# A change to a kernel

A Trainium2 kernel in raw Bass. Each change is traced through the code before it is run; then its result is given, and at the end why.

## The inputs

From the reference program:

~~~python
kernel_name = 'mk_hybrid_d1_jaxref_r8_73b810'
~~~

The reference program's inputs, by name, type and shape:

~~~text
L0_attn_a_x: float32 [8, 512, 128]
L0_attn_a_in_proj_w: float32 [4, 384, 128]
L0_attn_a_in_proj_b: float32 [4, 384]
L0_attn_a_out_proj_w: float32 [4, 128, 128]
L0_attn_a_out_proj_b: float32 [4, 128]
L0_attn_a_ffn1_w: float32 [4, 512, 128]
L0_attn_a_ffn1_b: float32 [4, 512]
L0_attn_a_ffn2_w: float32 [4, 128, 512]
L0_attn_a_ffn2_b: float32 [4, 128]
L0_attn_a_ln1_w: float32 [4, 128]
L0_attn_a_ln1_b: float32 [4, 128]
L0_attn_a_ln2_w: float32 [4, 128]
L0_attn_a_ln2_b: float32 [4, 128]
L0_attn_a_final_w: float32 [128]
L0_attn_a_final_b: float32 [128]
L0_attn_b_W_q: float32 [128, 128]
L0_attn_b_W_k: float32 [128, 128]
L0_attn_b_W_v: float32 [128, 128]
L0_attn_b_W_o: float32 [128, 128]
L0_ffn_centroids: float32 [8, 128]
L0_ffn_Wp: float32 [128, 128]
L0_ffn_bp: float32 [128]
L0_ffn_W1: float32 [8, 128, 512]
L0_ffn_b1: float32 [8, 512]
L0_ffn_W2: float32 [8, 512, 128]
L0_ffn_b2: float32 [8, 128]
~~~

## The kernel

This version passes the check below. Parts that the changes do not touch are left out, as marked.

~~~python
import math
from contextlib import ExitStack
import numpy as np
import concourse.bass as bass
from concourse import mybir
F32 = mybir.dt.float32
BF16 = mybir.dt.bfloat16
ALU = mybir.AluOpType
ACT = mybir.ActivationFunctionType
AX = mybir.AxisListType
P = 128
D = 128
T = 512
TT = T // P
JOBS = 8
H, HD = 16, 8
LAYERS = 4
FT = 4
E = 8
EPS = 1e-5
NEG = -3.0e38
# ... lines 22 to 32 stand in the diff
CHUNKS = PAIRS * CPP
CPQ = 2 * CPP
HCOLS = 1536
PCOLS = 1280
SKEW = 2 * CPP
# ... lines 38 to 44 left out
CAPS = tuple(n * T for n in STREAMS)
GTILES = tuple((2 * n + E * (TILE - 1)) // TILE for n in CAPS)
GROWS = tuple(E * n + (k - 2 * n // TILE) * TILE for n, k in zip(CAPS, GTILES))
GBASE = (0, GROWS[0])
ETILES = sum(GTILES)
WN = 2 * FT * P + FT + D
DEEP = 6
CLEAR = N_ALIBI * H * T // D
# ... lines 53 to 57 left out
def hybrid_kernel(nc, x, apack, fpack, final, bpack, mpack, b2e, w1e, w2e,
                  alibi, rope, out, part_scr):
    ctx = ExitStack()
    with ctx:
# ... lines 62 to 66 left out
        ident = sb("ident", [P, P])
        ident_b = sb("ident_b", [P, P], BF16)
        mask_a = sb("mask_a", [P, P], BF16)
        mask_b = sb("mask_b", [P, P], BF16)
        half = sb("half", [P, TT])
# ... lines 72 to 84 left out
        xnT = sb("xnT", [P, T])
        xnT2 = sb("xnT2", [P, T])
        qk = sb("qk", [P, 2, T])
        resid = sb("resid", [P, 2, T])
        rtmp = sb("rtmp", [P, 2, T])
        parts = sb("parts", [P, 2, NPART, T], BF16)
        QS = [sb(f"QS{i}", [P, H, T], BF16) for i in range(2)]
        KS = [sb(f"KS{i}", [P, H, T], BF16) for i in range(2)]
        V = [sb(f"V{i}", [P, TT, H, HD + 1]) for i in range(4)]
        big = sb("big", [P, 12288])
        Pq = [big[:, n * 4 * HCOLS:(n + 1) * 4 * HCOLS].rearrange("p (h c) -> p h c", h=4) for n in range(2)]
# ... lines 96 to 109 left out
        mx = sb("mx", [P, H, 10])
# ... lines 111 to 113 left out
        mT = sb("mT", [NPART * H, T], BF16)
        spare = sb("spare", [P, 4])
        OT = sb("OT", [P, QUADS, T])
# ... lines 117 to 137 left out
        before = sb("before", [P, E + 1, E])
# ... lines 139 to 150 left out
        e_pack = nc.dram_tensor("e_pack", [E, P, WN], F32, kind="Internal").ap()
        y_rows = nc.dram_tensor("y_rows", [sum(GROWS), D], F32, kind="Internal").ap()
        bank = [ctx.enter_context(nc.psum_tensor(f"bank{i}", [P, T], F32)) for i in range(8)]
        bankA, bankB = bank[0:3], bank[3:5]
        bankPV, bankF, bankR = bank[5], bank[6], bank[7]
# ... lines 156 to 160 left out
        const_zero = sem("const_zero")
        pv_clear = sem("pv_clear")
        load_const = sem("load_const")
        alibi_loaded = [sem(f"alibi_loaded{n}") for n in range(2)]
        alibi_cleared = sem("alibi_cleared")
# ... lines 166 to 192 left out
        stack_loaded = [sem(f"stack_loaded{g}") for g in range(QUADS)]
        a_ready = sem("a_ready")
        a_used = sem("a_used")
# ... lines 196 to 199 left out
        m_loaded = sem("m_loaded")
# ... lines 201 to 223 left out
        ey_added = sem("ey_added")
# ... lines 225 to 244 left out
        cproj_pow = sem("cproj_pow")
# ... lines 246 to 256 left out
        class Chain:
# ... lines 258 to 265 left out
            def end(self):
# ... lines 267 to 269 left out
                return buf[:, J * TT:(J + 1) * TT, :]
            return buf[:, bass.ds(J * TT, TT), :]
        def tile1(buf, J, t):
            if isinstance(J, int):
                return buf[:, J * TT + t, :]
# ... lines 275 to 280 stand in the diff
        def position(b, i, pos, jobs, job_a, job_b, extras):
            ja, ca = divmod((i + 1) * CHUNKS + pos + SKEW, CHUNKS)
            for what, rel, at in extras:
                if at == (pos, 0) and 0 <= i + rel < jobs:
                    what(b, i + rel)
# ... lines 286 to 292 left out
        def order(encoder, rope, tile, finish):
            for n in range(-2 * CHUNKS, ENC * CHUNKS):
                encoder(n // CHUNKS, n % CHUNKS)
            tiles_order(0, lambda n: encoder(ENC + n // CHUNKS, n % CHUNKS), tile, finish,
                        lambda n: rope(-2 + n // CHUNKS, n % CHUNKS))
            for n in range(-2 * CHUNKS + 2 * GTILES[1] - HEAD_LAG, JOBS * CHUNKS):
                rope(n // CHUNKS, n % CHUNKS)
            tiles_order(1, lambda n: rope(JOBS + n // CHUNKS, n % CHUNKS), tile, finish, None)
        def tiles_order(round_, tail, tile, finish, head):
            p = 0
            for h in range(2 * ETILES):
                while p < min(2 * CHUNKS, TAIL_LEAD + TAIL_RATE * h):
# ... lines 305 to 308 left out
                if q >= 0:
                    finish(round_, q)
                    if head and q >= HEAD_LAG:
                        head(q - HEAD_LAG)
# ... lines 313 to 326 left out
        def slot_loads(round_, k):
            return round_ * len(range(k, ETILES, DEEP))
# ... lines 329 to 339 left out
        def _(pe):
            mm = nc.tensor.matmul
# ... lines 342 to 356 left out
            def route_project(S):
                pe.wait_ge(rxnT_ready, S + 1)
                mm(bankT[S // JOBS][:], mp_sb[:, MP_WP:MP_WP + D], xnT2[:], start=True, stop=True).then_inc(xp_ready, 1)
            def route_dots(S):
                pe.wait_ge(cproj_ready, 1)
                pe.wait_ge(xpT_ready, 2 * (S + 1))
                bk, sq = bankT[S // JOBS], sqT[S // JOBS]
                for t in range(TT):
                    mm(bk[:, t * 16:t * 16 + E], xpT[:, t * P:(t + 1) * P], cproj[:], start=True, stop=True)
                    last = mm(bk[:, t * 16 + E:t * 16 + E + 1], sq[:, t * P:(t + 1) * P], ones[:, 0:1],
                              start=True, stop=True)
                last.then_inc(r_ready, 1)
            def route_ranks(S):
# ... lines 370 to 376 left out
                first = first_of_group(S)
                ranks = bankR[:, 0:TT * E].rearrange("p (t e) -> p t e", t=TT)
                mm(ranks, lower_b[:], sel_b[:], start=True, stop=False)
                for d in range(1, TT):
                    last = mm(ranks[:, d:TT, :], ones_b[:], sel_b[:, 0:TT - d, :], start=False,
                              stop=(first and d == TT - 1))
                if not first:
                    for t in range(TT):
                        last = mm(ranks[:, t, :], ones_b[:], selsum_b[:, (S - 1) % 2, :], start=False, stop=(t == TT - 1))
                if last_of_group(S):
                    last = mm(bankR[:, 64:64 + E], ones_b[:], selsum_b[:, S % 2, :], start=True, stop=True)
                last.then_inc(rank_made, 1)
            def attention(base, jobs, rope_job):
                def xt(b, j):
# ... lines 391 to 394 left out
                    elif j == 1:
                        pe.wait_ge(v_ready, b + 1)
                    transposes(xn_ready, ln_index(b, j), xt_ready)
                def project(b, j, k):
# ... lines 399 to 404 left out
                    mm(bankF[:], ap_sb[:, k * D:(k + 1) * D], xnT[:], start=True, stop=True).then_inc(proj_ready, 1)
                def project_rope(b, j, k):
# ... lines 407 to 410 left out
                    mm(bankF[:], bp_sb[:, k * D:(k + 1) * D], xnT[:], start=True, stop=True).then_inc(rproj_ready, 1)
                def project_v(b, j):
                    if rope_job:
                        pe.wait_ge(rproj_used, ROPE_EACH * (j + 1))
                        wv = bp_sb[:, 4 * D:5 * D]
                    else:
                        pe.wait_ge(qk_ready, 2 * (b + j) + 2)
                        wv = ap_sb[:, 2 * D:3 * D]
                    for t in range(TT):
# ... lines 420 to 452 stand in the diff
                    last = mm(blocks, ident_b[:], mask_b[:].unsqueeze(1).broadcast_to([P, 2 if k in (1, 3, 4) else 1, P]),
                              start=False, stop=True)
                    last.then_inc(b_ready, 1)
                def pv(b, j, g, tiles_of_keys):
                    if tiles_of_keys[0] == 0:
                        pe.wait_ge(exp_done, CHUNKS * (b + j) + CPQ * (g + 1))
                        if g == 0:
                            pe.wait_ge(v_ready, b + j + 1)
                        if j > 0 or g > 0:
# ... lines 462 to 468 stand in the diff
                        last.then_inc(pv_done, 1)
                def ot_transposes(b, j, t):
                    if t == 0:
                        pe.wait_ge(ot_done, QUADS * (b + j + 1))
                        if rope_job and j > 0:
                            pe.wait_ge(slots_ready, JOBS + j)
                            if last_of_group(j - 1):
                                pe.wait_ge(table_step, 12 * group(JOBS + j - 1) + 1)
                        if j > 0:
# ... lines 478 to 485 stand in the diff
                    for t in range(TT):
                        last = nc.tensor.transpose(bankR[:, t * P:(t + 1) * P], attn[:, t, :], ident[:])
                    last.then_inc(attnT_made, 1)
                def out_project(b, j):
                    pe.wait_ge(attnT_ready, b + j + 1)
# ... lines 491 to 493 left out
                    for t in range(TT):
                        last = mm(bankR[:, t * D:(t + 1) * D], attnT[:, t * P:(t + 1) * P], wo, start=True, stop=True)
                    last.then_inc(o_ready, 1)
                def max_transposes(b, j):
# ... lines 498 to 502 left out
                    for t in range(TT):
                        last = nc.tensor.transpose(mT_ps[:, t * P:(t + 1) * P],
                                                   mparts[:, t, :], ident_b[:])
# ... lines 506 to 510 left out
                def ffn_up(b, j, ft):
# ... lines 512 to 515 left out
                    mm(bankG[ft][:], fp_sb[:, FP_W1 + ft * P:FP_W1 + (ft + 1) * P], xnT[:],
                       start=True, stop=True).then_inc(h_ready, 1)
                def ffn_down(b, j, t):
# ... lines 519 to 524 left out
                    for ft in range(FT):
                        last = mm(bankR[:, t * D:(t + 1) * D], fhT[:, ft, t * P:(t + 1) * P],
# ... lines 527 to 541 left out
                for g, rel, at in ((3, -1, ((1, 1), (2, 1), (3, 1))), (0, 0, ((14, 1), (18, 1), (19, 1))), (1, 0, second),
                                   (2, 0, ((32, 1), (33, 1), (34, 1)))):
                    for n, kts in enumerate(((0,), (1,), (2, 3))):
# ... lines 545 to 558 left out
            def rows_to_columns(round_, i):
                n = round_ * ETILES + i
                pe.wait_ge(w_loaded[i % DEEP], 2 * 16 * (slot_loads(round_, i % DEEP) + i // DEEP + 1))
                if i == 0:
                    jobs = ENC + round_ * JOBS
                    pe.wait_ge(a_used, CHUNKS * jobs)
                    pe.wait_ge(exp_done, CHUNKS * jobs)
# ... lines 566 to 578 left out
            def down(round_, i):
                n = round_ * ETILES + i
                pe.wait_ge(egelu_done, FT * (n + 1))
                if n >= 2:
                    pe.wait_ge(ey_added, n - 1)
                for h in range(2):
                    for ft in range(FT):
                        last = mm(bankY[n % 2][:, h * D:(h + 1) * D], hT[n % 2][:, ft, h * P:(h + 1) * P],
                                  W2[i % DEEP][:, ft, :], start=(ft == 0), stop=(ft == FT - 1))
                last.then_inc(ey_ready, 1)
            def tile(round_, i, half_tile):
                if half_tile == 0:
# ... lines 591 to 593 left out
                    if i + 1 < ETILES:
                        rows_to_columns(round_, i + 1)
                else:
                    if i >= 1:
                        down(round_, i - 1)
                    if i == ETILES - 1:
# ... lines 600 to 604 left out
            mm(bankR[:, 0:E], ones_square, cn[:, 0, :], start=True, stop=True).then_inc(c_made, 1)
            order(attention(0, ENC, False), attention(ENC, JOBS, True), tile, lambda round_, q: None)
        @block.scalar
        def _(act):
# ... lines 609 to 612 left out
            def route_squares(S):
                act.wait_ge(xp_ready, S + 1)
                bk = bankT[S // JOBS]
                A(xpT, bk[:], ACT.Identity, bias=mp_sb[:, MP_BP:MP_BP + 1]).then_inc(xpT_ready, 1)
                A(sqT[S // JOBS], bk[:], ACT.Square, bias=mp_sb[:, MP_BP:MP_BP + 1]).then_inc(xpT_ready, 1)
            def attention(base, jobs, rope_job):
# ... lines 619 to 627 left out
                def evac_qk(b, j, k):
                    if k == 0 and j % 4 == 0:
                        A(bqs[:], ap_sb[:, AP_COL + 2:AP_COL + 3], ACT.Copy, scale=1.0 / math.sqrt(HD)).then_inc(bqs_ready, 4)
# ... lines 631 to 634 left out
                    if k == 0:
                        A(qk[:, 0, :], bankF[:], ACT.Identity, bias=bqs[:], scale=1.0 / math.sqrt(HD)).then_inc(qk_ready, 1)
# ... lines 637 to 639 left out
                def exps(b, j, c):
                    pair, k = divmod(c, CPP)
                    g = pair // 2
                    if c % CPQ == 0 and (j > 0 or g >= 2):
                        act.wait_ge(pv_done, QUADS * (b + j) + g - 1)
                    if c == 0 and j == 0 and rope_job:
                        for n in range(3):
# ... lines 647 to 658 stand in the diff
                    act.wait_ge(pv_done, QUADS * (b + j) + g + 1)
                    if g == 0 and j > 0:
                        act.wait_ge(otT_ready, TT * (b + j))
                    A(OT[:, g, :], bankPV[:], ACT.Copy).then_inc(ot_done, 1)
                def evac_attn(b, j):
                    act.wait_ge(attnT_made, b + j + 1)
                    A(attnT[:], bankR[:], ACT.Copy).then_inc(attnT_ready, 1)
# ... lines 666 to 669 left out
                extras += [(lambda b, j, g=g, at=at: evac_ot(b, j, g), 0, (at, 1)) for g, at in enumerate((20, 26 if rope_job else 30, 35))]
# ... lines 671 to 694 left out
            def columns(round_, i):
                n = round_ * ETILES + i
                if i == 0:
                    act.wait_ge(pv_done, QUADS * (ENC + round_ * JOBS))
                act.wait_ge(ex_ready, n + 1)
                A(xcols[n % 2], bankX[:, 0:TILE], ACT.Copy).then_inc(exT_ready, 1)
            def tile(round_, i, half_tile):
                n = round_ * ETILES + i
                if half_tile:
                    if i + 1 < ETILES:
# ... lines 705 to 717 left out
        def _(dve):
# ... lines 719 to 730 left out
            def ln_apply(n, J, power=rstd_ready, done=xn_ready, in_place=False):
                dve.wait_ge(power, n + 1)
                for t in range(TT):
                    row = tile1(xs, J, t)
# ... lines 735 to 747 left out
            def final_apply(M):
                dve.wait_ge(rrstd_ready, 2 * M + 1)
                for t in range(TT):
                    row = xs[:, M * TT + t, :]
                    last = v.tensor_scalar(row, row, rmv[:, t, 0:1], rrstd[:, t:t + 1], ALU.subtract, ALU.mult)
                last.then_inc(rfin_step, 1)
            def expert_apply(S, n):
                M = S % JOBS
# ... lines 756 to 770 left out
            def distances(S):
                ch = Chain(dve, route_step, S, 18)
                dve.wait_ge(r_ready, S + 1)
                bk = bankT[S // JOBS]
# ... lines 775 to 844 left out
            def places(S):
# ... lines 846 to 849 left out
                if last_of_group(S):
                    v.tensor_copy(tab[:, 0, 0:E], bankR[:, 64:64 + E]).then_inc(table_step, 1)
# ... lines 852 to 886 left out
            def route_layernorm(S):
                M = S % JOBS
# ... lines 889 to 899 left out
            def combine(S):
                M = S % JOBS
                dve.wait_ge(y_gathered[S % 2], 16 * 2 * TT * (S // 2 + 1))
                for k in range(2):
                    for t in range(TT):
                        row = xs[:, M * TT + t, :]
# ... lines 906 to 925 left out
            def attention(base, jobs, rope_job):
# ... lines 927 to 970 left out
                def take_v(b, j):
                    dve.wait_ge(proj_ready, (3 * ENC + j + 1) if rope_job else 3 * (b + j) + 3)
                    dst = V[j % 4][:, :, :, 0:HD]
                    src = bankF[:].rearrange("p (t h d) -> p t h d", t=TT, h=H)
                    if j >= 4:
                        dve.wait_ge(pv_done, QUADS * (b + j - 3))
                    if rope_job:
                        v.tensor_copy(dst, src).then_inc(v_ready, 1)
                    else:
                        bias = ap_sb[:, AP_BV:AP_BV + D].rearrange("p (h d) -> p h d", h=H)
# ... lines 981 to 995 stand in the diff
                    ch = Chain(dve, max_step, b + j, 4)
                    dve.wait_ge(a_used, CHUNKS * (b + j + 1))
                    for t, (lo, n) in enumerate([(7, 1), (8, 2), (4, 3), (0, 4)]):
                        last = v.tensor_reduce(mneg[:, t, :], mx[:, :, lo:lo + n], axis=AX.X, op=ALU.max, negate=True)
# ... lines 1000 to 1002 left out
                    ch.link(v.tensor_copy(mparts[:, :, 0 * H:1 * H], mneg[:]))
                    ch.link(v.tensor_tensor(mres[:], mneg[:], mparts[:, :, 0 * H:1 * H], ALU.subtract))
                    ch.link(v.tensor_copy(mparts[:, :, 1 * H:2 * H], mres[:]))
                    ch.end()
                    v.tensor_tensor(mparts[:, :, 2 * H:3 * H], mres[:], mparts[:, :, 1 * H:2 * H],
                                    ALU.subtract).then_inc(mparts_ready, 1)
# ... lines 1009 to 1015 stand in the diff
                    heads = bankR[:].rearrange("p (h c) -> p h c", h=H)
                    ch = Chain(dve, norm_step, TT * (b + j) + t, 1)
                    ch.link(v.reciprocal(rl[:], heads[:, :, HD]))
                    ch.end()
                    if t == 0 and j > 0:
                        dve.wait_ge(attnT_made, b + j)
                    v.tensor_tensor(attn[:, t, :].rearrange("p (h d) -> p h d", h=H), heads[:, :, 0:HD],
                                    rl[:].unsqueeze(2).broadcast_to([P, H, HD]), ALU.mult).then_inc(norm_done, 1)
                def add_x(b, j):
                    dve.wait_ge(o_ready, b + j + 1)
                    rows = tiles(xs, stream(b, j))
                    o = bankR[:].rearrange("p (t d) -> p t d", t=TT)
                    v.tensor_tensor(rows, rows, o, ALU.add).then_inc(x_added, 1)
                    dve.wait_ge(x_added, 2 * (b + j) + 1)
                    if rope_job:
                        v.tensor_copy(spare[:, 0:1], half[:, 0:1]).then_inc(x_added, 1)
                    else:
                        bo = fp_sb[:, FP_BO:FP_BO + D].unsqueeze(1).broadcast_to([P, TT, D])
                        v.tensor_tensor(rows, rows, bo, ALU.add).then_inc(x_added, 1)
# ... lines 1035 to 1039 left out
                def ffn_add(b, j):
                    dve.wait_ge(y_ready, b + j + 1)
                    rows = tiles(xs, stream(b, j))
                    y = bankR[:].rearrange("p (t d) -> p t d", t=TT)
                    v.tensor_tensor(rows, rows, y, ALU.add).then_inc(f_added, 1)
                    dve.wait_ge(f_added, 2 * (b + j) + 1)
                    b2 = fp_sb[:, FP_B2:FP_B2 + D].unsqueeze(1).broadcast_to([P, TT, D])
                    v.tensor_tensor(rows, rows, b2, ALU.add).then_inc(f_added, 1)
# ... lines 1048 to 1076 left out
            def add_bias(round_, i):
# ... lines 1078 to 1081 left out
                v.tensor_tensor(yrows[n % 3], bankY[n % 2][:, 0:2 * D].rearrange("p (h d) -> p h d", h=2),
                                B2[i % DEEP].unsqueeze(1).broadcast_to([P, 2, D]), ALU.add).then_inc(ey_added, 1)
# ... lines 1084 to 1097 left out
            v.memset(bankPV[:], 0.0).then_inc(pv_clear, 1)
# ... lines 1099 to 1112 left out
            ch.link(v.tensor_copy(cn[:, 2, :], bankR[:, 0:E]), wait=False)
# ... lines 1114 to 1123 left out
            v.tensor_copy(spare[:, 0:1], half[:, 0:1]).then_inc(cproj_ready, 1)
            order(attention(0, ENC, False), attention(ENC, JOBS, True), tile, finish)
        @block.gpsimd
        def _(pool):
# ... lines 1128 to 1131 left out
            g.memset(half[:], 0.5).then_inc(const_done, 1)
            g.memset(mhalf[:], -0.5).then_inc(const_done, 1)
            g.memset(ident[:], 0.0).then_inc(const_zero, 1)
            g.memset(ident_b[:], 0.0).then_inc(const_zero, 1)
            g.memset(mask_a[:], 0.0).then_inc(const_zero, 1)
            g.memset(mask_b[:], 0.0).then_inc(const_zero, 1)
            pool.wait_ge(const_zero, 4)
            for m in (ident, ident_b):
                g.affine_select(out=m[:], in_=m[:], compare_op=ALU.not_equal, fill=1.0, base=0,
                                pattern=[[-1, P]], channel_multiplier=1).then_inc(const_done, 1)
            g.affine_select(out=mask_a[:], in_=mask_a[:], compare_op=ALU.is_ge, fill=NEG, base=0,
# ... lines 1143 to 1149 left out
            for i in range(len(V)):
                g.memset(V[i][:], 1.0).then_inc(const_done, 1)
            g.memset(ones_b[:], 1.0).then_inc(const_done, 1)
            g.memset(lower_b[:], 1.0).then_inc(const_zero, 1)
            g.memset(before[:], 1.0).then_inc(const_zero, 1)
            pool.wait_ge(const_zero, 6)
# ... lines 1156 to 1159 left out
            for dst, base, pattern in (
                    (iota_e[:], -E, [[0, TT], [1, E]]), (row0[:, 0], GBASE[0], [[0, TT], [CAPS[0], E]]),
                    (row0[:, 1], GBASE[1], [[0, TT], [CAPS[1], E]]), (iota_m[:], 0, [[0, E], [TILE, CAPS[0] // TILE]]),
                    (iota_t[:], 0, [[1, GTILES[0]]])):
                g.iota(dst, pattern=pattern, base=base, channel_multiplier=0,
                       allow_small_or_imprecise_dtypes=True).then_inc(const_done, 1)
# ... lines 1166 to 1178 stand in the diff
                    rsqrt(ln_init(k))
            def final_rows(M):
                rows = xs[:, M * TT:(M + 1) * TT, :]
                fw = fin_sb[:, 0:D].unsqueeze(1).broadcast_to([P, TT, D])
                fb = fin_sb[:, D:2 * D].unsqueeze(1).broadcast_to([P, TT, D])
                pool.wait_ge(rfin_step, 4 * M + 1)
                g.tensor_tensor(rows, rows, fw, ALU.mult).then_inc(rfin_step, 1)
                pool.wait_ge(rfin_step, 4 * M + 2)
                g.tensor_tensor(rows, rows, fb, ALU.add).then_inc(rfin_step, 1)
                pool.wait_ge(rfin_step, 4 * M + 3)
                pool.wait_ge(xr_loaded, 16 * (M + 1))
                g.tensor_tensor(rows, rows, xload, ALU.add).then_inc(rfin_step, 1)
# ... lines 1191 to 1193 left out
            def norm_root(S):
                pool.wait_ge(route_step, 18 * S + 2)
                g.tensor_tensor(s4[:, 1, :], s4[:, 0, :], half[:], ALU.pow).then_inc(route_pow, 1)
            def picked_root(S):
                pool.wait_ge(pick_step, 15 * S + 15)
                g.tensor_tensor(picks[:, 2:4, :], picks[:, 2:4, :],
                                half[:].unsqueeze(1).broadcast_to([P, 2, TT]), ALU.pow).then_inc(route_pow, 1)
# ... lines 1201 to 1209 left out
            def gather(S):
                m = S % JOBS
                if first_of_group(S):
                    for n in range(3):
                        done = S // JOBS * ETILES + (GTILES[0] if m == 0 else ETILES)
# ... lines 1215 to 1220 left out
                elif S < 2:
# ... lines 1222 to 1226 left out
            def attention(base, jobs, rope_job):
# ... lines 1228 to 1239 left out
                def second_stack(b, j):
                    if isinstance(b, int) and b + j == 0:
                        pool.wait_ge(p3_ready, 2)
                        init_stack(1)
                def clear_alibi(b, j):
# ... lines 1245 to 1251 stand in the diff
                    extras += [(lambda b, j, n=n: first_ln(b, j, n), 2, (17 + 8 * n, 1)) for n in range(2)]
                    route = ((lambda S: route_rsqrt(2 * S), 1), (final_rows, 4), (lambda S: route_rsqrt(2 * S + 1), 8),
                             (norm_root, 20), (picked_root, 27)) + tuple(
                                 (lambda S, k=k: scatter(S, k), 35 + k) for k in range(TT))
                    extras += [(lambda b, j, what=what: what(j - ROUTE) if j >= ROUTE else None, -2, (pos, 1))
# ... lines 1257 to 1268 left out
            def finish(round_, q):
                S, at = divmod(q - COMBINE_FROM[round_], COMBINE_EVERY)
# ... lines 1271 to 1279 left out
            g.tensor_tensor(cn[:, 1, :], cn[:, 2, :], half[:, 0:1].broadcast_to([P, E]),
# ... lines 1281 to 1286 left out
        def _(sp):
            xv = x.rearrange("b (t p) d -> p (b t) d", p=P)
            ov = out.rearrange("b (t p) d -> p (b t) d", p=P)
            sp.dma_start(xs[:, 0:TT, :], xv[:, 0:TT, :]).then_inc(x_loaded[0], 16)
            for dst, src in ((ap_sb, apack[0]), (fp_sb, fpack[0])):
                sp.dma_start(dst[:], src).then_inc(apack_loaded if dst is ap_sb else fpack_loaded, 16)
            for dst, src in ((fin_sb, final), (bp_sb, bpack), (mp_sb, mpack[:, 0:MP_B1])):
                sp.dma_start(dst[:], src).then_inc(load_const, 16)
            sp.dma_start(xs[:, TT:, :], xv[:, TT:, :]).then_inc(x_loaded[1], 16)
            def attention(base, jobs, rope_job):
                def layer(b, j):
                    return (b + j) // JOBS if isinstance(b, int) else ((b + j) >> 3) & (LAYERS - 1)
                def load_front(b, j):
                    if j % 4 == 0:
                        sp.wait_ge(v_ready, b + j)
                        src = apack[bass.ds(layer(b, j), 1)].rearrange("a p n -> p (a n)")
                        sp.dma_start(ap_sb[:], src).then_inc(apack_loaded, 16)
                def load_rear(b, j):
                    if j % 4 == 0 and j > 0:
                        sp.wait_ge(f_added, 2 * (b + j))
                        src = fpack[bass.ds(layer(b, j), 1)].rearrange("a p n -> p (a n)")
                        sp.dma_start(fp_sb[:], src).then_inc(fpack_loaded, 16)
                def store(b, j):
                    for k in range(2):
                        sp.wait_ge(p3_ready, 2 * (b + j) + k + 1)
                        sp.dma_start(part_scr[j % 2, k].rearrange("a p t -> p a t"),
                                     parts[:, k, :, :]).then_inc(parts_stored, 16)
                def load(b, j, q):
# ... lines 1315 to 1338 stand in the diff
                def pack_experts(b, j):
                    if j == 1:
                        rows = e_pack.rearrange("e p f -> p e f")
                        for dst, src in ((rows[:, :, 0:FT * P], w1e.rearrange("p (e f) -> p e f", e=E)),
                                         (rows[:, :, FT * P:2 * FT * P], w2e.rearrange("p (e f) -> p e f", e=E)),
                                         (rows[:, :, 2 * FT * P:2 * FT * P + FT],
                                          mpack[:, MP_B1:MP_N].rearrange("p (e f) -> p e f", e=E)),
                                         (rows[:, :, WN - D:WN], b2e.unsqueeze(0).broadcast_to([P, E, D]))):
                            sp.dma_start(dst, src).then_inc(e_packed, 16)
                def residual(b, j):
                    if j >= ROUTE:
                        M = j - ROUTE
                        if M >= 1:
                            sp.wait_ge(rfin_step, 4 * M)
                        sp.dma_start(rtmp[:, 0, :].rearrange("p (t d) -> p t d", t=TT),
                                     xv[:, M * TT:(M + 1) * TT, :]).then_inc(xr_loaded, 16)
                def clear_rows(b, j):
                    for n in range(max(2 * (j - 1), 0), min(2 * j, CLEARS)):
                        r0 = n * CLEAR
                        w = min(CLEAR, sum(GROWS) - r0)
                        for rows in (x_rows, y_rows):
                            sp.dma_start(rows[r0:r0 + w, :].rearrange("(r k) d -> r (k d)", k=T // D),
                                         alibi[2].rearrange("a h t -> (a h) t")[0:w * D // T, :]).then_inc(x_cleared, 16)
# ... lines 1362 to 1365 left out
            def load_tile(round_, i):
                g, slot = i // GTILES[0], i % DEEP
                at = i - g * GTILES[0]
                if round_ == 0 and i == 0:
                    sp.wait_ge(e_packed, 64)
                if at == 0:
                    sp.wait_ge(table_ready, GROUPS * round_ + g + 1)
                    for n in range(2):
                        sp.wait_ge(x_scattered[n], 16 * TT * (round_ * JOBS + (STREAMS[0], JOBS)[g]))
                if i >= DEEP:
                    sp.wait_ge(ey_added, round_ * ETILES + i - DEEP + 1)
                elif i in (0, 4):
                    sp.wait_ge(pv_done, QUADS * (ENC + round_ * JOBS) - (1 if i == 0 else 0))
                e = sp.value_load(table[g][0:1, 0, at:at + 1], min_val=0, max_val=E - 1)
                r = sp.value_load(table[g][0:1, 1, at:at + 1], min_val=0, max_val=sum(GROWS) - TILE)
                sp.dma_start(xrows[slot], x_rows[bass.ds(r, TILE), :].rearrange("(h p) d -> p h d", p=P)).then_inc(w_loaded[slot], 16)
                sp.dma_start(pack[slot], e_pack[bass.ds(e, 1), :, :].rearrange("a p f -> p (a f)")).then_inc(w_loaded[slot], 16)
                row_of[i] = r
            def store_tile(round_, i):
                n = round_ * ETILES + i
                sp.wait_ge(ey_added, n + 1)
                sp.dma_start(y_rows[bass.ds(row_of[i], TILE), :].rearrange("(h p) d -> p h d", p=P),
                             yrows[n % 3]).then_inc(y_stored[n % 3], 16)
            row_of = {}
            def tile(round_, i, half_tile):
                if half_tile == 0:
# ... lines 1392 to 1394 left out
                    if i + DEEP - 1 < ETILES:
                        load_tile(round_, i + DEEP - 1)
                elif i >= 1:
# ... lines 1398 to 1400 left out
            def finish(round_, q):
                if round_ == 0 and q == 0:
                    sp.wait_ge(y_ready, ENC)
                    sp.dma_start(rope_sb[:], rope).then_inc(rope_loaded, 16)
            order(attention(0, ENC, False), attention(ENC, JOBS, True), tile, finish)
            for j in range(JOBS):
                sp.wait_ge(combined, JOBS + j + 1)
                sp.dma_start(ov[:, j * TT:(j + 1) * TT, :], xs[:, j * TT:(j + 1) * TT, :]).then_inc(stored, 16)
            sp.wait_ge(stored, 16 * JOBS)
def kernel(**inputs):
# ... lines 1411 to 1445 left out
    hi, lo = (pos // 8 * 8).astype(f), (pos % 8).astype(f)
    alibi = np.zeros((3, N_ALIBI, H, T), f)
# ... lines 1448 to 1452 left out
    at = np.minimum(pos, 255).astype(f)
# ... lines 1454 to 1457 left out
    C, S = cos[dim // 2], sin[dim // 2] * np.where(dim % 2 == 0, -1, 1)[:, None].astype(f)
# ... lines 1459 to 1466 left out
    part_scr = nc.dram_tensor("part_scr", [2, 2, NPART, P, T], BF16, kind="Internal").ap()
# ... lines 1468 to 1470 left out
~~~

## The check

Each version is built for the chip and then run in the instruction-level simulator with its race detector on. The run must end, and the outputs must be finite and agree with the reference within bounds. A version can fail by a data race, a semaphore race, a deadlock, NaN or inf, wrong values, a read of memory that it has not written, or a refusal by the build. The simulator fills memory that was never written with NaN and refuses most reads of bytes that still belong to an earlier tile.

## Change 1, to the kernel above

~~~diff
--- before.py
+++ after.py
@@ -22,11 +22,17 @@
 N_CONST = 21
 ONES_PAIR = float(np.array([0x3F803F80], np.uint32).view(np.float32)[0])
 NPART = 3
-ROW_ALIBI = NPART * NPART * HD
+LOW_ROWS, HIGH_ROWS = (0, 60), (64, 124)
+LOW_ALL, HIGH_ALL = (0, 87), (0, 124)
+LOW_ALIBI, HIGH_ALIBI = 0, 112
+LOW_MAX, HIGH_MAX = 84, 37
+LOW_Q = ((12, 0, 3), (36, 1, 2), (52, 2, 3), (76, 1, 1))
+LOW_K = ((12, 0, 3), (36, 0, 2), (52, 0, 3), (76, 2, 3))
+HIGH_Q = ((40, 1, 1), (48, 2, 3), (72, 1, 2), (88, 0, 3))
+HIGH_K = ((40, 2, 3), (48, 1, 3), (64, 0, 1), (72, 0, 2), (88, 0, 3))
 N_ALIBI = 12
-ROW_MAX = 96
-ROWS = ROW_MAX + NPART
-LOADS = 2 * NPART
+LOADS = len(LOW_Q) + len(LOW_K) + len(HIGH_Q) + len(HIGH_K)
+MAX_LOADS = 2 * NPART
 PAIRS = H // 2
 QUADS = H // 4
 CPP = 5
@@ -275,6 +281,8 @@
             return buf[:, bass.ds(J * TT + t, 1), :].rearrange("p a d -> p (a d)")
         A_CHUNKS = [[(0, 0, 3)], [(0, 0, 2), (0, 384, 0)], [(1, 0, 3)], [(1, 0, 2), (1, 384, 0)],
                     [(0, 0, 1), (1, 256, 1)]]
+        def head_of(g, n):
+            return 2 * g + n % 2 + 8 * (n // 2)
         B_CHUNKS = [[(0, 0, 0)], [(0, 0, 1), (0, 384, 3)], [(1, 0, 0)], [(1, 0, 1), (1, 384, 3)],
                     [(0, 0, 2), (1, 256, 2)]]
         KT_COL = [0, 512, 1024, 896]
@@ -420,33 +428,38 @@
                         last = mm(bankF[:, t * D:(t + 1) * D], xnT[:, t * P:(t + 1) * P], wv, start=True, stop=True)
                     last.then_inc(proj_ready, 1)
                 def pass_a(b, j, c):
-                    pair, k = divmod(c, CPP)
+                    if c % 2:
+                        return
                     if c % CPQ == 0:
-                        pe.wait_ge(stack_loaded[pair // 2], LOADS * 16 * (b + j + 1))
-                    if c == 0:
-                        if j > 0:
-                            pe.wait_ge(a_used, CHUNKS * (b + j))
-                        elif rope_job:
-                            pe.wait_ge(ey_added, ETILES)
-                    elif j > 0 or c >= 3:
-                        pe.wait_ge(a_used, CHUNKS * (b + j) + c - 2)
-                    Q, K, bk = QS[j % 2], KS[j % 2], bankA[c % 3]
-                    for n, (h, col, t) in enumerate(A_CHUNKS[k]):
-                        hh, w = 2 * pair + h, (t + 1) * P
-                        mm(bk[:, col:col + w], Q[0:ROW_MAX, hh, t * P:(t + 1) * P], K[0:ROW_MAX, hh, 0:w],
-                           start=True, stop=False)
-                        last = mm(bk[:, col + w - P:col + w], ident_b[:], mask_a[:], start=False, stop=True)
-                    last.then_inc(a_ready, 1)
+                        pe.wait_ge(stack_loaded[c // CPQ], LOADS * 16 * (b + j + 1))
+                    if c == 0 and j == 0 and rope_job:
+                        pe.wait_ge(ey_added, ETILES)
+                    n = CHUNKS * (b + j) + c
+                    if n >= 2:
+                        pe.wait_ge(a_used, n - 1)
+                    Q, K = QS[j % 2], KS[j % 2]
+                    for i, (head, col, t) in enumerate(A_CHUNKS[c % CPQ // 2]):
+                        for half, (lo, hi) in enumerate((LOW_ROWS, HIGH_ROWS)):
+                            hh, w = 2 * (c // CPQ) + head + 8 * half, (t + 1) * P
+                            mm(bankA[(n + half) % 3][:, col:col + w], Q[lo:hi, hh, t * P:(t + 1) * P], K[lo:hi, hh, 0:w],
+                               start=(i == 0), stop=False)
+                    blocks = (slice(3, 4), slice(2, 4), slice(3, 4), slice(2, 4), slice(1, 4, 2))[c % CPQ // 2]
+                    width = 1 if blocks.start == 3 else 2
+                    for half in range(2):
+                        tiles_of_rows = bankA[(n + half) % 3][:].rearrange("p (n c) -> p n c", c=P)
+                        mm(tiles_of_rows[:, blocks, :], ident_b[:], mask_a[:].unsqueeze(1).broadcast_to([P, width, P]),
+                           start=False, stop=True).then_inc(a_ready, 1)
                 def pass_b(b, j, c):
                     pair, k = divmod(c, CPP)
                     if c == 0:
-                        pe.wait_ge(m_loaded, 48 * (b + j + 1))
+                        pe.wait_ge(m_loaded, 16 * MAX_LOADS * (b + j + 1))
                     if j > 0 or c >= 2:
                         pe.wait_ge(exp_done, CHUNKS * (b + j) + c - 1)
                     Q, K, bk = QS[j % 2], KS[j % 2], bankB[c % 2]
                     for n, (h, col, t) in enumerate(B_CHUNKS[k]):
-                        hh, w = 2 * pair + h, T - t * P
-                        mm(bk[:, col:col + w], K[0:ROWS, hh, t * P:(t + 1) * P], Q[0:ROWS, hh, t * P:T],
+                        hh, w = pair + 8 * h, T - t * P
+                        lo, hi = (LOW_ALL, HIGH_ALL)[h]
+                        mm(bk[:, col:col + w], K[lo:hi, hh, t * P:(t + 1) * P], Q[lo:hi, hh, t * P:T],
                            start=(n == 0), stop=False)
                     tiles_of_rows = bk[:].rearrange("p (n c) -> p n c", c=P)
                     blocks = tiles_of_rows[:, 0:TT:(4, 3, 4, 3, 2)[k], :]
@@ -462,7 +475,7 @@
                             pe.wait_ge(ot_done, QUADS * (b + j) + g)
                     for kt in tiles_of_keys:
                         for h in range(4):
-                            last = mm(bankPV[32 * h:32 * h + HD + 1, kt * P:T], V[j % 4][:, kt, 4 * g + h, :],
+                            last = mm(bankPV[32 * h:32 * h + HD + 1, kt * P:T], V[j % 4][:, kt, head_of(g, h), :],
                                       Pq[g % 2][:, h, KT_COL[kt]:KT_COL[kt] + T - kt * P],
                                       start=(kt == 0), stop=(kt == TT - 1))
                     if kt == TT - 1:
@@ -478,8 +491,9 @@
                             pe.wait_ge(x_added if rope_job else f_added, 2 * (b + j) - 1)
                     else:
                         pe.wait_ge(norm_done, TT * (b + j) + t)
+                    by_head = bankR[:].rearrange("p (b g c) -> p g b c", b=2, g=QUADS)
                     for g in range(QUADS):
-                        last = nc.tensor.transpose(bankR[:, g * P:(g + 1) * P], OT[:, g, t * P:(t + 1) * P], ident[:])
+                        last = nc.tensor.transpose(by_head[:, g], OT[:, g, t * P:(t + 1) * P], ident[:])
                     last.then_inc(otT_ready, 1)
                 def attn_transposes(b, j):
                     pe.wait_ge(norm_done, TT * (b + j + 1))
@@ -647,12 +661,12 @@
                             act.wait_ge(y_stored[n], 16 * len(range(n, ETILES, 3)))
                     act.wait_ge(b_ready, CHUNKS * (b + j) + c + 1)
                     bk = bankB[c % 2]
-                    h0 = 2 * (pair % 2)
+                    h0 = pair % 2
                     if k < 4:
-                        dst = Pq[g % 2][:, h0 + k // 2, (k % 2) * T:(k % 2) * T + T]
+                        dst = Pq[g % 2][:, h0 + 2 * (k // 2), (k % 2) * T:(k % 2) * T + T]
                         src = bk[:]
                     else:
-                        dst = Pq[g % 2][:, h0:h0 + 2, 2 * T:PCOLS]
+                        dst = Pq[g % 2][:, h0:h0 + 3:2, 2 * T:PCOLS]
                         src = bk[:].rearrange("p (h c) -> p h c", h=2)
                     A(dst, src, ACT.Exp).then_inc(exp_done, 1)
                 def evac_ot(b, j, g):
@@ -981,15 +995,16 @@
                         v.tensor_tensor(dst, src, bias.unsqueeze(1).broadcast_to([P, TT, H, HD]),
                                         ALU.add).then_inc(v_ready, 1)
                 def maxima(b, j, c):
-                    pair, k = divmod(c, CPP)
-                    dve.wait_ge(a_ready, CHUNKS * (b + j) + c + 1)
-                    bk = bankA[c % 3]
+                    n = CHUNKS * (b + j) + c
+                    dve.wait_ge(a_ready, n + 1)
+                    bk = bankA[n % 3]
+                    k, half = divmod(c % CPQ, 2)
+                    h = 2 * (c // CPQ) + 8 * half
                     if k < 4:
-                        h = 2 * pair + k // 2
-                        dst = mx[:, h, 4 * (k % 2):4 * (k % 2) + 4]
+                        dst = mx[:, h + k // 2, 4 * (k % 2):4 * (k % 2) + 4]
                         src = bk[:].rearrange("p (n c) -> p n c", n=4)
                     else:
-                        dst = mx[:, 2 * pair:2 * pair + 2, 8:10]
+                        dst = mx[:, h:h + 2, 8:10]
                         src = bk[:].rearrange("p (h n c) -> p h n c", h=2, n=2)
                     v.tensor_reduce(dst, src, axis=AX.X, op=ALU.max).then_inc(a_used, 1)
                 def negate_split(b, j):
@@ -1009,7 +1024,7 @@
                 def evac_max(b, j):
                     dve.wait_ge(mT_made, b + j + 1)
                     if j >= 1:
-                        dve.wait_ge(m_loaded, 48 * (b + j))
+                        dve.wait_ge(m_loaded, 16 * MAX_LOADS * (b + j))
                     v.tensor_copy(mT[:], mT_ps[0:NPART * H, :]).then_inc(mT_ready, 1)
                 def normalise(b, j, t):
                     dve.wait_ge(otT_ready, TT * (b + j) + t + 1)
@@ -1166,13 +1181,15 @@
             pool.wait_ge(const_done, N_CONST)
             def init_stack(i):
                 q4, k4 = (S[i][:].rearrange("p h t -> p (h t)").bitcast(F32) for S in (QS, KS))
-                g.memset(q4[64:ROW_MAX, :], 0.0).then_inc(const_zero, 1)
-                g.memset(k4[64:ROW_MAX, :], 0.0).then_inc(const_zero, 1)
+                low, high = slice(0, H * T // 4), slice(H * T // 4, H * T // 2)
+                g.memset(q4[0:64, high], 0.0).then_inc(const_zero, 1)
+                g.memset(k4[0:64, high], ONES_PAIR).then_inc(const_zero, 1)
                 pool.wait_ge(const_zero, 8 + 3 * i)
-                g.memset(k4[ROW_MAX:ROWS, :], ONES_PAIR).then_inc(const_zero, 1)
+                g.memset(k4[64:96, low], ONES_PAIR).then_inc(const_zero, 1)
                 pool.wait_ge(const_zero, 9 + 3 * i)
                 for S, rows in ((QS, alibi[0]), (KS, alibi[1])):
-                    g.dma_start(S[i][ROW_ALIBI:ROW_ALIBI + N_ALIBI, :, :], rows).then_inc(alibi_loaded[i], 16)
+                    for row, h in ((LOW_ALIBI, 0), (HIGH_ALIBI, 8)):
+                        g.dma_start(S[i][row:row + N_ALIBI, h:h + 8, :], rows[:, h:h + 8, :]).then_inc(alibi_loaded[i], 16)
             def first_ln(b, j, n):
                 k = 2 * j + n
                 if isinstance(b, int) and 0 < k < JOBS:
@@ -1245,7 +1262,9 @@
                     if j == 0:
                         pool.wait_ge(x_added, 2 * ENC)
                         for i in range(2):
-                            g.dma_start(QS[i][ROW_ALIBI:ROW_ALIBI + N_ALIBI, :, :], alibi[2]).then_inc(alibi_cleared, 16)
+                            for row, h in ((LOW_ALIBI, 0), (HIGH_ALIBI, 8)):
+                                g.dma_start(QS[i][row:row + N_ALIBI, h:h + 8, :],
+                                            alibi[2][:, h:h + 8, :]).then_inc(alibi_cleared, 16)
                 if not rope_job:
                     extras += [(second_stack, 2, (14, 1))]
                     extras += [(lambda b, j: rsqrt(b + j, fln_step, frstd_ready), -1, (20, 1))]
@@ -1315,24 +1334,27 @@
                     if q == 0:
                         sp.wait_ge(parts_stored, 32 * (b + j + 1))
                         if rope_job and j == 0:
-                            sp.wait_ge(alibi_cleared, 32)
+                            sp.wait_ge(alibi_cleared, 64)
                         if isinstance(b, int) and b == 0 and j < 2:
-                            sp.wait_ge(alibi_loaded[j], 32)
+                            sp.wait_ge(alibi_loaded[j], 64)
                     if j >= 2:
                         sp.wait_ge(b_ready, CHUNKS * (b + j - 2) + CPQ * (q + 1))
-                    heads = slice(q * 4 * T, (q + 1) * 4 * T)
-                    for n in range(NPART):
-                        src = part_scr[j % 2, 0, n].rearrange("(d h) t -> d (h t)", d=HD)[:, heads]
-                        sp.dma_start(QS[j % 2][n * 24:(n + 1) * 24, 4 * q:4 * q + 4, :],
-                                     src.unsqueeze(0).broadcast_to([NPART, HD, 4 * T])).then_inc(stack_loaded[q], 16)
-                        src = part_scr[j % 2, 1].rearrange("a (d h) t -> (a d) (h t)", d=HD)[:, heads]
-                        sp.dma_start(KS[j % 2][n * 24:(n + 1) * 24, 4 * q:4 * q + 4, :],
-                                     src).then_inc(stack_loaded[q], 16)
+                    for h, q_rows, k_rows in ((2 * q, LOW_Q, LOW_K), (2 * q + 8, HIGH_Q, HIGH_K)):
+                        heads = slice(h * T, (h + 2) * T)
+                        for row, n, times in q_rows:
+                            src = part_scr[j % 2, 0, n].rearrange("(d h) t -> d (h t)", d=HD)[:, heads]
+                            sp.dma_start(QS[j % 2][row:row + HD * times, h:h + 2, :],
+                                         src.unsqueeze(0).broadcast_to([times, HD, 2 * T])).then_inc(stack_loaded[q], 16)
+                        for row, first, end in k_rows:
+                            src = part_scr[j % 2, 1, first:end].rearrange("a (d h) t -> (a d) (h t)", d=HD)[:, heads]
+                            sp.dma_start(KS[j % 2][row:row + HD * (end - first), h:h + 2, :],
+                                         src).then_inc(stack_loaded[q], 16)
                 def load_max(b, j):
                     sp.wait_ge(mT_ready, b + j + 1)
                     for a in range(NPART):
-                        sp.dma_start(QS[j % 2][ROW_MAX + a:ROW_MAX + a + 1, :, :],
-                                     mT[a * H:(a + 1) * H, :]).then_inc(m_loaded, 16)
+                        for row, h in ((LOW_MAX, 0), (HIGH_MAX, 8)):
+                            sp.dma_start(QS[j % 2][row + a:row + a + 1, h:h + 8, :],
+                                         mT[a * H + h:a * H + h + 8, :]).then_inc(m_loaded, 16)
                 extras = [(store, 2, (14, 1)), (lambda b, j: load(b, j, 0), 2, (15, 1)),
                           (lambda b, j: load(b, j, 1), 2, (20, 1)), (load_max, 1, (33 if rope_job else 35, 1)),
                           (lambda b, j: load(b, j, 2), 2, (36, 1)), (lambda b, j: load(b, j, 3), 2, (39, 1))]
~~~

### Trace

1. The diff, in order.
 - Constants: row maps for a LOW layout (heads 0-7) and a HIGH layout (heads 8-15); `LOADS` is now 17 and `MAX_LOADS` 6.
 - `head_of`: slot-to-head map.
 - `pass_a`: works on pairs of chunks, 60-row operands, `bankA[(n + half) % 3]`, new `a_used` wait, `a_ready` once per half.
 - `pass_b`: heads `pair + 8 * h`, rows 0:87 or 0:124, new `m_loaded` count.
 - `pv`: V indexed by `head_of`.
 - `ot_transposes`: a 3-D output view of bankR.
 - `exps`: other Pq slots, a stride of 2 for `k == 4`.
 - `maxima`: bank from `n`, head from `c`. `evac_max`: count.
 - `init_stack`, `clear_alibi`: memsets and alibi DMAs by head half.
 - `load`, `load_max`: new rows and counts.

2. Row map LOW. Q: 0-11 alibi, 12-35 q0 three times, 36-51 q1 twice, 52-75 q2 three times, 76-83 q1, 84-86 max. K: 12-35 k0 k1 k2, 36-51 k0 k1, 52-75 k0 k1 k2, 76-83 k2. All nine products occur once. Rows 0:60 hold alibi, q0·k0..2, q1·k0..1 and q2·k0. The dropped terms only shift the maximum by a tiny amount, and softmax cancels the shift.

3. Row map HIGH. Q: 37-39 max, 40-47 q1, 48-71 q2, 72-87 q1, 88-111 q0, 112-123 alibi. K: 40-47 k2, 48-63 k1 k2, 64-71 k0, 72-87 k0 k1, 88-111 k0 k1 k2. Again nine products; rows 64:124 hold q2·k0, q1·k0..1, q0·k0..2 and alibi, the same 60 terms.

4. Is any row read by `pass_b` unwritten? LOW Q rows 0-86 all come from DMA. LOW K rows 84-86 come from `g.memset(k4[64:96, low], ONES_PAIR)`, whose rows 64-83 are then overwritten. HIGH Q rows 0-36 are zero from `q4[0:64, high]`, and K rows 0-39 there are ones, so the padding adds 0 and the max rows multiply 1. `H * T // 4` = 2048 fp32 words is eight heads of 512 bf16. Everything is written.

5. Order of those writes. `const_zero` stands at 6 on entry; two memsets give 8, the third 9, both waited for; with i = 1 it is 11 and 12. Four alibi DMAs follow, 64, and `load` waits `alibi_loaded[j]` at 64 before it overwrites memset rows. `clear_alibi` issues 2 × 2 DMAs, and the wait is 64. Counts agree.

6. `stack_loaded[q]`: 4 + 4 + 4 + 5 = 17 DMAs, 272 per job, as `LOADS * 16`. Can job j+1's increments meet job j's wait? `load(j+1, 0)` first waits `b_ready` at CHUNKS*(j-1)+10. With SKEW = 10, pass A of job j, chunk 0 runs at i = j-2, pos 30, and chunk 10 at i = j-1, pos 0, ahead of that b chunk on the PE. The wait for job j has passed by then; quads 2 and 3 have the larger b counts. No such mixing.

7. `m_loaded`: 3 × 2 DMAs = 96, matched in `pass_b` and `evac_max`. `load_max` writes LOW 84-86 and HIGH 37-39, outside the rows 0:60 and 64:124 that pass A reads. mT rows `a * H + h` to +8 fit heads h to h+8.

8. Does `load` overwrite a stack still read? Quad q now holds heads 2q, 2q+1, 2q+8, 2q+9. `pass_b` chunks 10q to 10q+9 use pairs 2q and 2q+1, so exactly these heads; `b_ready` at CPQ*(q+1) covers them, and pass A of that job precedes them through the maximum.

9. bankA rotation. Pair n=0 writes banks 0 and 1, no wait. Pair n=2 writes 2 and 0 after `a_used >= 1`, so chunk 0 is read. Pair n=4 writes 1 and 2 after `a_used >= 3`: chunks 1 and 2 are read. A middle trip, n=40 (next job, c=0): banks 1 and 2, last used by chunks 37 and 38, wait 39 covers both. Rope starts at n=1280, banks 2 and 0, after `ey_added`, with chunks 1277 and 1278 covered by 1279. `maxima` uses the same `n % 3`. The old full `a_used` wait at c == 0 is not needed.

10. Do the halves collide? They are row tiles at partitions 0 and 64; the Trainium skill's PSUM page forbids different row tiles in one bank at once. Each half keeps its own bank, and the mask matmul uses K=128, all rows, after them. The TensorE page says matmuls complete in program order. No collision shows.

11. Accumulation. `start=(i == 0)` clears a bank's bits on all 128 partitions; the i=1 matmul lands on disjoint columns with clear bits and overwrites. Mask blocks: chunk 0 block 3 (t=3, cols 384-511); chunk 1 blocks 2 and 3; chunk 4, t=1 twice, blocks 1 and 3 by `slice(1, 4, 2)`. Widths 1, 2, 1, 2, 2 agree.

12. `maxima` for c=9: k=4, half=1, h=8, writing `mx[:, 8:10, 8:10]`; c=6: k=3, half 0, head 1, columns 4:8. `negate_split`'s offsets (7,1), (8,2), (4,3), (0,4) match. `a_ready` rises n+1 then n+2, as waited.

13. Deadlock? A pair needs chunk n-2 reduced, one closer than before. DVE reaches that chunk two positions earlier and its operands come from a pair already issued. The DVE extras around it are mostly left out, so a cycle cannot be shown.

14. `exps`: pair 3, k=2: g=1, slot 1 + 2 = 3, head_of(1,3) = 2+1+8 = 11 = pair + 8. For k=4, `h0:h0 + 3:2` gives slots 1 and 3. `pv` takes the same head's V.

15. `ot_transposes`: c is 64 wide; by_head[:, g] is [128, 2, 64]. Source row 32*slot + d: slot 1 goes to g*64 + 32 + d, head 2g+1; slot 2 to 256 + g*64, head 2g+8. `normalise` reads natural order. The output is fp32, so the skill's warning about narrow transposes does not apply. Would a 3-D output against 2-D input be refused? It is 128 columns in one bank, a legal pattern; no printed line refuses it.

16. DMA shapes: Q destination [8·times, 2, 512] against [times, 8, 1024], and K's (a d) merges since 8 × 16 × 512 = 128 × 512. Sizes agree.

17. Forecast: nothing found fails. The riskiest new access is the second half's bank write at (n+1) % 3, closed by `pe.wait_ge(a_used, n - 1)`. What remains is the 3-D transpose output and the hidden bank aliases. A pass is expected.

Verdict before the run: it passes the check (chance of passing: 77 in 100).

### Result

The version passed the check. It also gave the right result on a Trainium2 chip.

## Why change 1 passed

A near version failed with a data race:

~~~text
RaceCondition: Serialization hazard (Pool instruction with Q7 core 2 writing SBUF partitions 32-47 then Pool instruction with Q7 core 0 writing SBUF partitions 32-47): the earlier instruction is Pool instruction #36 and engine Pool is only synchronized with Pool instructions through #35 when the current instruction issues; two Q7 cores both reading, or both writing, the same 16 SBUF partitions at the same time can corrupt data and hang the Pool engine (seen on trn2 hardware). Make the Pool engine wait for the earlier instruction's completion before it issues the current one.
Earlier instruction:
[cut]
~~~

From that version to this one:

~~~diff
--- before.py
+++ after.py
@@ -1184,8 +1184,8 @@
                 low, high = slice(0, H * T // 4), slice(H * T // 4, H * T // 2)
                 g.memset(q4[0:64, high], 0.0).then_inc(const_zero, 1)
-                g.memset(k4[0:32, high], 0.0).then_inc(const_zero, 1)
-                g.memset(k4[32:64, high], ONES_PAIR).then_inc(const_zero, 1)
+                g.memset(k4[0:64, high], ONES_PAIR).then_inc(const_zero, 1)
+                pool.wait_ge(const_zero, 8 + 3 * i)
                 g.memset(k4[64:96, low], ONES_PAIR).then_inc(const_zero, 1)
-                pool.wait_ge(const_zero, 10 + 4 * i)
+                pool.wait_ge(const_zero, 9 + 3 * i)
                 for S, rows in ((QS, alibi[0]), (KS, alibi[1])):
                     for row, h in ((LOW_ALIBI, 0), (HIGH_ALIBI, 8)):
~~~

The change could most easily have broken in `init_stack`, on the Pool engine. `g.memset(q4[0:64, high], 0.0)` starts at partition 0, so Q7 core 2 writes partitions 32-47. The passing version follows it with `g.memset(k4[0:64, high], ONES_PAIR)`, which also starts at 0. Each core keeps its own 16 partitions and runs its two shares in order.

The near version split that fill, and `k4[32:64, high]` starts at 32, so core 0 writes 32-47. The message reports core 2 and then core 0 writing 32-47, with the engine synchronized only through #35 and the earlier write being #36. The printed part of it does not name the tensors. The pair is likely the `q4[0:64, high]` memset and the `k4[32:64, high]` memset, since `k4[0:32, high]` uses only cores 0 and 1. The two tensors share no bytes; the rule, from the message, is about partitions.

`k4[64:96, low]` is the remaining shifted start: core 0 takes 64-79. It shares no partition with the two memsets before it. `pool.wait_ge(const_zero, 8 + 3 * i)` lets it issue only after their completion, and `pool.wait_ge(const_zero, 9 + 3 * i)` holds later Pool work until it is done. Both counts fit: 6 on entry, then 8 and 9; 11 and 12 for the second stack.

The trace in hindsight. The forecast was right, but the trace did not test the risk that the near version shows. Step 5 counted `const_zero` correctly (8, 9, 11, 12) and closed on "Counts agree" without asking which Q7 core writes which partitions.

Step 6 is false at the first job, of the encoder and again of the rope, whose `j` also starts at 0: "`load(j+1, 0)` first waits `b_ready`". With j = 0 the load is for job 1, and `if j >= 2:` skips that wait. What keeps jobs 0 and 1 apart there is not fully printed. The same skip makes step 8 too broad: rope jobs 0 and 1 reload the stacks of the last encoder jobs without a `b_ready` wait, and there `alibi_cleared`, issued behind `pool.wait_ge(x_added, 2 * ENC)`, covers them.

Step 6 also rests on left-out lines for where `pass_b` sits in `position`, and step 13 on DVE extras that are mostly left out. The run settles step 13's deadlock doubt and step 15's question whether the build takes the 3-D transpose output.

To carry over. When a change adds or splits Pool memsets, work out from each operand's start partition which Q7 core writes each group of 16 partitions, across different tensors too. Require a completion wait or an explicit drain wherever an instruction gives a group to a different core than an earlier instruction that has not yet been waited for, adjacent or not, if both read the group or both write it.
